# A change to a kernel

A Trainium2 kernel in raw Bass. Each change is traced through the code before it is run; then its result is given, and at the end why.

## The inputs

From the reference program:

~~~python
kernel_name = 'mk_xattn_ffn_d2_seqx_r8_f35d84'
~~~

The reference program's inputs, by name, type and shape:

~~~text
x: float32 [32, 128, 128]
ctx_1024: float32 [32, 77, 128]
L0_xattn_Wq: float32 [128, 128]
L0_xattn_bq: float32 [128]
L0_xattn_Wk: float32 [128, 128]
L0_xattn_bk: float32 [128]
L0_xattn_Wv: float32 [128, 128]
L0_xattn_bv: float32 [128]
L0_xattn_Wo: float32 [128, 128]
L0_xattn_bo: float32 [128]
L0_ffn_Wg: float32 [128, 16]
L0_ffn_w1: float32 [16, 128, 512]
L0_ffn_w2: float32 [16, 512, 128]
L1_ffn_W_up: float32 [512, 128]
L1_ffn_W_down: float32 [128, 512]
L1_ffn_W_q: float32 [512, 128]
L1_ffn_keys: float32 [4, 64, 2, 64]
L1_ffn_down_embed: float32 [512, 128]
L1_ffn_up_embed: float32 [512, 128]
~~~

## The kernel

This version passes the check below. Parts that the changes do not touch are left out, as marked.

~~~python
from contextlib import ExitStack
import numpy as np
import concourse.bass as bass
from concourse import mybir
F32 = mybir.dt.float32
BF16 = mybir.dt.bfloat16
U32 = mybir.dt.uint32
ALU = mybir.AluOpType
ACT = mybir.ActivationFunctionType
AXX = mybir.AxisListType.X
P = 128
D = 128
NT = 32
# ... lines 14 to 22 left out
NE = 16
CAP = NT * P // NE
F = 512
FC = F // P
NBUF = 4
HP = 4
NK = 64
TOP = 8
PE_N = 512
XI = PE_N // NK
LATE = 4
SUMS = TOP + (TOP - 1) * LATE
DENSE = XI * NK
WIDE = DENSE + SUMS
HD = 1
# ... lines 38 to 40 left out
class Steps:
    def __init__(self, eng, sem):
        self.eng, self.sem, self.n = eng, sem, 0
    def turn(self):
        self.eng.sem_clear(self.sem)
        self.n = 0
    def mark(self, ins):
        ins.then_inc(self.sem, 1)
        self.n += 1
        return self.n
    def need(self, n):
        self.eng.wait_ge(self.sem, n)
    def __call__(self, ins):
        self.need(self.mark(ins))
def program(nc, a):
    with ExitStack() as ctx:
        def sb(name, shape, dt=F32):
            return ctx.enter_context(nc.sbuf_tensor(f"{name}_sb", shape, dt))
        def sem(name):
            return ctx.enter_context(nc.semaphore(name))
        bank = [ctx.enter_context(nc.psum_tensor(f"bank{n}", [P, 512], F32)) for n in range(8)]
        two = range(2)
        x_all = sb("x_all", [P, NT, D])
        ctx_nat = sb("ctx_nat", [TK, NT, D])
        ctx_t = sb("ctx_t", [P, NT, TK])
        ident = sb("ident", [P, P])
        head_mask = sb("head_mask", [P, KA])
        before = sb("before", [P, P], BF16)
# ... lines 69 to 75 left out
        vv = [arena[:, p, :].rearrange("p (h w) -> p h w", h=HP) for p in two]
        pp = [arena[:, 2 + p, :].rearrange("p (h w) -> p h w", h=HP) for p in two]
# ... lines 78 to 93 left out
        w_down_t = sb("w_down_t", [P, FC, D])
        down_t = sb("down_t", [P, PE_N])
        up_e = sb("up_e", [P, FC, D])
        wq1 = sb("wq1", [P, HP, D])
        keys1 = sb("keys1", [P, HP, NK])
        z1 = sb("z1", [P, 2 * HP * NK])
# ... lines 100 to 132 left out
        w2 = [sb(f"w2_{b}", [P, FC, D]) for b in range(NBUF)]
        made_row = [sb(f"made_row{p}", [P, BT], U32) for p in two]
        yg = [sb(f"yg{p}", [P, BT, D]) for p in two]
        sc = [sb(f"sc{p}", [P, BT, TK]) for p in two]
        cmax = [sb(f"cmax{p}", [P, BT]) for p in two]
# ... lines 138 to 156 stand in the diff
        consts, pool_steps, dve_steps = sem("consts"), sem("pool_steps"), sem("dve_steps")
        x_in = [sem(f"x_in{p}") for p in two]
        zeroed = sem("zeroed")
        z_mm, z_ready = sem("z_mm"), sem("z_ready")
        (stat1_ready, rstd1_ready, stat2_ready, rstd2_ready, xn_ready, xnt_mm, xnt_ready, kv_mm, km_ready, vm_ready, g_mm, g_ready, u_mm, u_ready,
         sc_mm, shift_ready, exp_ready, attn_ready, at_mm, at_ready, o_mm, x1_ready, xh_ready, xht_mm, xht_ready,
         lg_mm, lshift_ready, lexp_ready, oh_ready, carry_ready, loc_mm, loc_read, rows_ready) = map(sem, (
            "stat1_ready rstd1_ready stat2_ready rstd2_ready xn_ready xnt_mm xnt_ready kv_mm km_ready vm_ready g_mm g_ready u_mm u_ready "
            "sc_mm shift_ready exp_ready attn_ready at_mm at_ready o_mm x1_ready xh_ready xht_mm xht_ready "
            "lg_mm lshift_ready lexp_ready oh_ready carry_ready loc_mm loc_read rows_ready").split())
# ... lines 167 to 170 left out
        xet_mm, xet_ready, h_mm, h_lo, h_hi, y_mm, y_ready = map(sem, "xet_mm xet_ready h_mm h_lo h_hi y_mm y_ready".split())
        y_out = [sem(f"y_out{p}") for p in two]
        made_row_ready = sem("made_row_ready")
        gathered = [sem(f"gathered{p}") for p in two]
        (x2_ready, cstat2_ready, crstd2_ready, cstat3_ready, crstd3_ready, cxn_ready, cxnt_mm, cxnt_ready, csc_mm, cmax_ready, cexp_ready, cpt_mm,
# ... lines 176 to 189 stand in the diff
            eng.dma_start(w1[b][:, :], a["w1"][bass.ds(e, 1), :, :].rearrange("o m f -> m (o f)")).then_inc(w_in[b], 16)
            eng.dma_start(w2[b][:, :, :], a["w2"][bass.ds(e, 1), :, :].rearrange("o (c f) m -> f (o c) m", c=FC)
                          ).then_inc(w_in[b], 16)
        x_rows = a["x"].rearrange("b t d -> t b d")
        out_rows = a["out"].rearrange("b t d -> t b d")
        def begin(eng, sems, by=1):
            for s in sems:
                eng.sem_inc(s, by)
# ... lines 198 to 201 left out
        def _(sp):
            begin(sp, (*x_in, *xe_in, *y_out, *xt_in), 16)
            def load_blocks(i):
                for p in two:
                    sp.wait_ge(x_in[p], 16 + 32 * i)
                    sp.dma_start(x_all[:, bass.ds(i * TT + p * BT, BT), :],
                                 x_rows[:, bass.ds(i * TT + p * BT, BT), :]).then_inc(x_in[p], 16)
                    sp.dma_start(ctx_t[:, bass.ds(i * TT + p * BT, BT), :],
                                 a["ctx_t"][:, bass.ds(i * TT + p * BT, BT), :]).then_inc(x_in[p], 16)
# ... lines 211 to 213 left out
            sp.dma_start(keys1[:, :, :], a["keys"]).then_inc(wts_z, 16)
# ... lines 215 to 229 left out
            def experts(i, more):
                for b in range(NBUF):
                    if more:
                        sp.wait_ge(xet_mm, 1 + NBUF * i + b + 1)
                        load_slots(i + 1, b)
                    sp.wait_ge(y_ready, 1 + NBUF * i + b + 1)
# ... lines 236 to 244 left out
            def load_d(i):
                for p in two:
                    sp.wait_ge(up_mm, 1 + 2 * i)
# ... lines 248 to 250 left out
            def store_d(i):
                for p in two:
                    sp.wait_ge(x4_ready, 1 + 2 * i + p + 1)
                    sp.dma_start(out_rows[:, bass.ds(i * 2 + p, 1), :],
                                 x_all[:, bass.ds(i * 2 + p, 1), :]).then_inc(stored[p], 16)
            sp.wait_ge(xt3_ready, 1 + 2)
            load_d(0)
            load_d(1)
            sp.wait_ge(xt3_ready, 1 + NB)
# ... lines 260 to 264 left out
            for p in two:
                sp.wait_ge(stored[p], 16 * (NT // 2))
        @block.gpsimd
        def _(pool):
# ... lines 269 to 293 left out
            def root(ready, dst, src, less_mean, bias, done):
                pool.wait_ge(*ready)
                step(pool.tensor_tensor(dst, src, minus_half[:, :], ALU.pow))
                pool.tensor_tensor(bias, less_mean, dst, ALU.mult).then_inc(done, 1)
# ... lines 298 to 332 left out
            def gathers(i, p, first=False):
                if not first:
                    pool.wait_ge(x2_ready, 2 * i + p)
                pool.tensor_copy(made_row[p][:, :], gather_row[:, bass.ds(i * TT + p * BT, BT)]).then_inc(made_row_ready, 1)
# ... lines 337 to 346 left out
            for p in two:
                gathers(0, p, first=True)
# ... lines 349 to 351 left out
            with pool.Fori(0, NI - 2) as i:
                step.turn()
                gathers(i + 2, 0)
                roots_c2(i + 1)
                gathers(i + 2, 1)
                roots_c3(i)
# ... lines 358 to 385 stand in the diff
                act.dma_start(t, src).then_inc(wts_kv, 16)
            for t, src in ((wq[:, :], a["wq"]), (wo_t[:, :], a["wo_t"]), (bq[:, :], a["bq"].rearrange("(e o) -> e o", o=1)),
                           (wg[:, :], a["wg"]),
                           (bo_rows[:, :], a["bo"].rearrange("(o e) -> o e", o=1).broadcast_to([KA, D]))):
                act.dma_start(t, src).then_inc(wts_a, 16)
            def copy(done, dst, src):
                act.activation(dst, src, ACT.Copy).then_inc(done, 1)
            def normalise(i, p, dst, scale, bias, done):
                for t in range(BT):
                    ins = act.activation(dst[:, t, :], x_all[:, bass.ds(i * TT + p * BT + t, 1), :].rearrange("p o d -> p (o d)"),
# ... lines 396 to 401 left out
            def turn(i, j, more):
# ... lines 403 to 415 left out
                if i is not None:
                    for p in two:
                        act.wait_ge(shift_ready, 2 * i + p + 1)
                        act.activation(attn[p][:, :, :], attn[p][:, :, :], ACT.Exp, scale=DH ** -0.5).then_inc(exp_ready, 1)
# ... lines 420 to 427 left out
                if j is not None:
                    act.wait_ge(lshift_ready, j + 1)
                    act.activation(lexp[:, :, :], lexp[:, :, :], ACT.Exp).then_inc(lexp_ready, 1)
# ... lines 431 to 438 left out
            with act.Fori(0, NE // NBUF) as i:
                def slots_out(b):
                    act.wait_ge(h_mm, 1 + NBUF * i + max(b - 1, 0))
                    act.wait_ge(xet_mm, 1 + NBUF * i + b + 1)
                    copy(xet_ready, xe_t[b % 2][:, :], bank[b % 2][:, 0:CAP])
                def relu_lo(b):
                    act.wait_ge(y_mm, 1 + NBUF * i + max(b - 1, 0))
                    act.wait_ge(h_mm, 1 + NBUF * i + b + 1)
# ... lines 447 to 458 left out
            def last_tokens_out(j):
                for p in two:
                    act.wait_ge(xt3_mm, 2 * j + p + 1)
                    copy(xt3_ready, x3_t[:, bass.ds(j * TT + p * BT, BT), :],
                         bank[4 * p][:, :].rearrange("p (b t) -> p b t", b=BT))
            def turn(i, j, more):
                if i is not None:
                    for p in two:
                        act.wait_ge(cxnt_mm, 2 * i + p + 1)
                        copy(cxnt_ready, xn_t[p][:, :, :], bank[4 * p][:, :].rearrange("p (b t) -> p b t", b=BT))
                if i is not None:
                    for p in two:
                        act.wait_ge(cmax_ready, 2 * i + p + 1)
                        for t in range(BT):
                            ins = act.activation(sc[p][:, t, :], sc[p][:, t, :], ACT.Exp, bias=cmax[p][:, t:t + 1],
                                                 accum_out=csum[p][:, t:t + 1])
                        ins.then_inc(cexp_ready, 1)
                    for p in two:
                        act.wait_ge(cpt_mm, 2 * i + p + 1)
                        copy(cpt_ready, p_t[p][:, :, :], bank[4 * p + 2][0:TK, :].rearrange("p (b t) -> p b t", b=BT))
                if more:
                    tokens(i + 1)
                if j is not None:
                    last_tokens_out(j)
            tokens(0)
            turn(0, None, True)
            with act.Fori(1, NI - 1) as i:
                turn(i, i - 1, True)
# ... lines 487 to 552 stand in the diff
                    pe.wait_ge(x_in[p], 16 + 32 * i + 32)
                    if i is not FIRST:
                        pe.wait_ge(shift_ready, 2 * i - 2 + p + 1)
                    kv = bank[4 * p][:, :].rearrange("p (v b k) -> p v b k", v=2, b=BT)
                    pe.matmul(kv[:, 0], wk_t[:, :], ctx_t[:, bass.ds(i * 2 * BT + p * BT, BT), 0:KA], start=True, stop=True)
                    pe.matmul(kv[:, 1], wv_t[:, :], ctx_t[:, bass.ds(i * 2 * BT + p * BT, BT), 0:KA], start=True, stop=True).then_inc(kv_mm, 1)
            def scores(i):
                for p in two:
                    pe.wait_ge(xn_ready, 2 * i + p + 1)
                    if i is not FIRST:
                        pe.wait_ge(xnt_ready, 2 * i)
                        pe.wait_ge(loc_read, i)
                    for t in range(BT):
                        ins = pe.transpose(bank[4 * p + 2][:, t * P:(t + 1) * P], xn[p][:, t, :], ident[:, :])
                    ins.then_inc(xnt_mm, 1)
                for p in two:
                    pe.wait_ge(km_ready, 2 * i + p + 1)
                    pe.wait_ge(x1_ready, 1 + 2 * i)
                    kf = km[p][:, :, :].rearrange("p b k -> p (b k)")
                    pe.matmul(bank[4 * p + 1][:, 0:BT * KA], wq[:, :], kf, start=True, stop=True)
                    pe.matmul(bank[4 * p + 1][0:1, BT * KA:2 * BT * KA], bq[:, :], kf, start=True, stop=True).then_inc(g_mm, 1)
                for p in two:
                    pe.wait_ge(xnt_ready, 2 * i + p + 1)
                    pe.wait_ge(g_ready, 2 * i + p + 1)
                    pe.wait_ge(vm_ready, 2 * i + p + 1)
                    pe.matmul(bank[4 * p][:, 0:BT * KA], ones_row[:, :], ck[p][:, :, :].rearrange("o b k -> o (b k)"),
                              start=True, stop=False)
                    for t in range(BT):
                        ins = pe.matmul(bank[4 * p][:, t * KA:(t + 1) * KA], xn_t[p][:, t, :], gk[p][:, t, :],
                                        start=False, stop=t == BT - 1)
                    ins.then_inc(sc_mm, 1)
            def values(i):
                for p in two:
                    pe.wait_ge(vm_ready, 2 * i + p + 1)
                    pe.wait_ge(at_ready, 1 + 2 * i)
# ... lines 588 to 597 left out
            def attention(i, p):
                pe.wait_ge(at_ready, 1 + 2 * i + p + 1)
# ... lines 600 to 602 left out
            def tokens_t(j, last=False):
                for p in two:
                    pe.wait_ge(xh_ready, 2 * j + p + 1)
                    if last:
                        pe.wait_ge(loc_read, 1 + j)
# ... lines 608 to 619 left out
            def places(j):
# ... lines 621 to 627 left out
                pe.wait_ge(carry_ready, 1 + j)
                pe.matmul(o.rearrange("p (b e) -> p b e", b=TT), ones_bf[:, :],
                          carry[:, :].unsqueeze(1).broadcast_to([P, TT, NE]), start=False, stop=True).then_inc(loc_mm, 1)
            FIRST = 0
# ... lines 632 to 641 left out
            def turn(i, more):
                scores(i)
                tokens_t(i - 1)
                values(i)
                logits(i - 1)
                probabilities_t(i)
                attention(i, 0)
                places(i - 1)
                attention(i, 1)
                if more:
                    keys_values(i + 1)
# ... lines 653 to 657 left out
            for s in two:
                for h in range(HP):
                    c, lo = s * 2 + h // 2, (h % 2) * NK
# ... lines 661 to 668 left out
            with pe.Fori(0, NE // NBUF) as i:
                def slots_t(b):
                    pe.wait_ge(xe_in[b], 16 + 16 * i + 16)
                    pe.wait_ge(xet_ready, 1 + NBUF * i + max(b - 1, 0))
                    for s in two:
                        ins = pe.transpose(bank[b % 2][:, s * P:(s + 1) * P], xe[b][:, s, :], ident[:, :])
                    ins.then_inc(xet_mm, 1)
                def hidden(b):
                    pe.wait_ge(w_in[b], 32 * i + 32)
                    pe.wait_ge(xet_ready, 1 + NBUF * i + b + 1)
                    for c in range(FC):
                        ins = pe.matmul(bank[2 + 2 * (b % 2) + c // 2][:, (c % 2) * CAP:(c % 2 + 1) * CAP],
                                        w1[b][:, c * P:(c + 1) * P], xe_t[b % 2][:, :], start=True, stop=True)
                    ins.then_inc(h_mm, 1)
                def make(b):
                    pe.wait_ge(h_lo, NBUF * i + b + 1)
                    pe.wait_ge(h_hi, NBUF * i + b + 1)
                    pe.wait_ge(y_ready, 1 + NBUF * i + max(b - 1, 0))
# ... lines 687 to 690 left out
                    ins.then_inc(y_mm, 1)
# ... lines 692 to 701 left out
            pe.wait_ge(y_ready, 1 + NE)
            pe.wait_ge(ctx_in, 16)
            def scores(i):
                for p in two:
                    pe.wait_ge(cxn_ready, 2 * i + p + 1)
                    if i is not FIRST:
                        pe.wait_ge(xt3_ready, 2 * i - 1)
                    for t in range(BT):
                        ins = pe.transpose(bank[4 * p][:, t * P:(t + 1) * P], xn[p][:, t, :], ident[:, :])
                    ins.then_inc(cxnt_mm, 1)
                for p in two:
                    pe.wait_ge(cxnt_ready, 2 * i + p + 1)
                    for t in range(BT):
                        ins = pe.matmul(bank[4 * p + 1][:, t * TK:(t + 1) * TK], xn_t[p][:, t, :],
                                        ctx_t[:, bass.ds(i * 2 * BT + p * BT + t, 1), :].rearrange("d o k -> d (o k)"),
                                        start=True, stop=True)
                    ins.then_inc(csc_mm, 1)
            def attention(i):
# ... lines 720 to 724 left out
                for p in two:
                    pe.wait_ge(cpt_ready, 1 + 2 * i + p + 1)
                    pe.wait_ge(x3_ready, 1 + 2 * i)
# ... lines 728 to 732 left out
            def tokens_t(j, last=False):
                for p in two:
                    pe.wait_ge(cxh_ready, 2 * j + p + 1)
                    if last:
                        pe.wait_ge(h1_ready, 1 + 2)
                    else:
                        pe.wait_ge(cxnt_ready, 2 * j + 4)
                    for t in range(BT):
                        ins = pe.transpose(bank[4 * p][:, t * P:(t + 1) * P], xh[p][:, t, :], ident[:, :])
                    ins.then_inc(xt3_mm, 1)
            scores(FIRST)
            attention(FIRST)
            with pe.Fori(1, NI) as i:
                scores(i)
# ... lines 747 to 761 stand in the diff
                    pe.wait_ge(h1_ready, 1 + 2 * i)
                    for c in range(FC):
# ... lines 764 to 805 stand in the diff
            def tile(i, p, t):
                return bass.ds(i * 2 * BT + p * BT + t, 1)
            def x_tile(i, p, t):
                return x_all[:, tile(i, p, t), :].rearrange("p o d -> p (o d)")
            def statistics(i, done, mv, ve, nm):
# ... lines 811 to 818 left out
                dve.tensor_scalar(ve[:, :], mv[:, :, 1], EPS, None, ALU.add).then_inc(done, 1)
# ... lines 820 to 825 left out
            def keys_values(i):
                for p in two:
                    dve.wait_ge(kv_mm, 2 * i + p + 1)
                    kv = bank[4 * p][:, :].rearrange("p (v b k) -> p v b k", v=2, b=BT)
                    for v, (dst, bias, done) in enumerate(((km, bk, km_ready), (vm, bv, vm_ready))):
                        dve.scalar_tensor_tensor(out=dst[p][:, :, :], in0=kv[:, v], scalar=bias[:, 0:1],
                                                 in1=head_mask[:, :].unsqueeze(1).broadcast_to([P, BT, KA]),
                                                 op0=ALU.add, op1=ALU.mult).then_inc(done, 1)
            def values(i):
                for p in two:
                    dve.wait_ge(u_mm, 2 * i + p + 1)
                    dve.scalar_tensor_tensor(out=uv[p][:, :, :], in0=bo_rows[:, :].unsqueeze(1).broadcast_to([KA, BT, D]),
                                             scalar=1.0 / HEADS_A,
                                             in1=bank[4 * p + 3][0:KA, :].rearrange("p (b d) -> p b d", b=BT),
                                             op0=ALU.mult, op1=ALU.add).then_inc(u_ready, 1)
            def shift(i, p):
# ... lines 842 to 845 left out
                dve.tensor_tensor(attn[p][:, :, :].rearrange("p b (j h) -> p b j h", j=KJ), s,
                                  m.unsqueeze(2).broadcast_to([P, BT, KJ, HEADS_A]), ALU.subtract).then_inc(shift_ready, 1)
            def divide(i, p):
# ... lines 849 to 853 left out
                dve.tensor_tensor(s, s, m.unsqueeze(2).broadcast_to([P, BT, KJ, HEADS_A]), ALU.mult).then_inc(attn_ready, 1)
            def add_attention(i):
                for p in two:
                    dve.wait_ge(o_mm, 2 * i + p + 1)
                    dve.tensor_tensor(x_all[:, blk(i, p), :], x_all[:, blk(i, p), :],
                                      bank[4 * p + 1][:, :].rearrange("p (b d) -> p b d", b=BT), ALU.add).then_inc(x1_ready, 1)
                hold(dve, x1_ready, 1 + 2 * i + 2)
                statistics(i, stat2_ready, mv2, ve2, nm2)
            def choices(j):
# ... lines 863 to 867 left out
                dve.tensor_tensor(lexp[:, :, :], logit[:, :, :], lmax[:, :, 0:1].broadcast_to([P, TT, NE]),
                                  ALU.subtract).then_inc(lshift_ready, 1)
# ... lines 870 to 873 left out
                dve.tensor_tensor(onehot[:, :, :], iota_e[:, :].unsqueeze(1).broadcast_to([P, TT, NE]),
                                  eidx[:, :].unsqueeze(2).broadcast_to([P, TT, NE]), ALU.is_equal).then_inc(oh_ready, 1)
            def rows(j):
# ... lines 877 to 879 left out
                summed = step.mark(dve.tensor_reduce(ohsum[:, :], onehot[:, :, :].rearrange("p b e -> p e b"), AXX, ALU.add))
                dve.tensor_tensor(place[:, :, :], onehot[:, :, :],
                                  bank[2][:, 256:256 + TT * NE].rearrange("p (b e) -> p b e", b=TT),
                                  ALU.mult).then_inc(loc_read, 1)
                step.need(summed)
                dve.tensor_tensor(carry[:, :], carry[:, :], ohsum[:, :], ALU.add).then_inc(carry_ready, 1)
                dve.wait_ge(loc_read, 1 + j + 1)
                step(dve.tensor_reduce(loc[:, :], place[:, :, :], AXX, ALU.add))
                dve.wait_ge(carry_ready, 1 + j + 1)
# ... lines 889 to 895 left out
                dve.tensor_tensor(scatter_row[:, :], row_f[:, :], dump_row[:, tiles], ALU.add).then_inc(rows_ready, 1)
# ... lines 897 to 900 left out
            def turn(i, j, more):
                step.turn()
                if i is not None:
                    keys_values(i)
                if more:
                    statistics1(i + 1, after=i)
                if i is not None:
                    shift(i, 0)
                    shift(i, 1)
                    divide(i, 0)
                    divide(i, 1)
                    values(i)
                if j is not None:
                    choices(j)
                    rows(j)
                if i is not None:
                    add_attention(i)
            statistics1(0)
            dve.wait_ge(consts, 2)
            dve.wait_ge(wts_kv, 64)
            dve.wait_ge(wts_a, 16 * 5)
            turn(0, None, True)
            with dve.Fori(1, NI - 1) as i:
                turn(i, i - 1, True)
# ... lines 925 to 932 stand in the diff
                    dve.wait_ge(y_mm, 1 + NBUF * i + max(b - 1, 0))
                    dve.wait_ge(h_mm, 1 + NBUF * i + b + 1)
                    dve.tensor_scalar(he[b % 2][:, 2:4, :], bank[3 + 2 * (b % 2)][:, :].rearrange("p (c s) -> p c s", c=2),
                                      0.0, None, ALU.max).then_inc(h_hi, 1)
                def rows_out(b):
                    dve.wait_ge(y_mm, 1 + NBUF * i + b + 1)
                    dve.wait_ge(y_out[b % 2], 16 + 32 * i + 16 * (b // 2))
                    dve.tensor_copy(ye[b % 2][:, :, :], bank[6 + b % 2][:, 0:CAP].rearrange("p (s d) -> p s d", s=2)
                                    ).then_inc(y_ready, 1)
# ... lines 942 to 948 left out
            def combine(i, p):
# ... lines 950 to 953 left out
                ins.then_inc(x2_ready, 1)
# ... lines 955 to 957 left out
            def last_tokens(j):
                dve.wait_ge(crstd3_ready, j + 1)
                for p in two:
# ... lines 961 to 964 left out
                    ins.then_inc(cxh_ready, 1)
            def maximum(i, p):
# ... lines 967 to 971 left out
                dve.tensor_reduce(cmax[p][:, :], sc[p][:, :, :], AXX, ALU.max, negate=True).then_inc(cmax_ready, 1)
            def add_attention(i):
# ... lines 974 to 976 left out
                for p in two:
# ... lines 978 to 981 left out
                    ins.then_inc(x3_ready, 1)
                hold(dve, x3_ready, 1 + 2 * i + 2)
                statistics(i, cstat3_ready, mv2, ve2, nm2)
            def turn(i, j, more):
                step.turn()
                for p in two:
                    if more:
                        combine(i + 1, p)
                    maximum(i, p)
                if more:
                    combined_statistics(i + 1)
                if j is not None:
                    last_tokens(j)
                add_attention(i)
            for p in two:
                combine(0, p)
            combined_statistics(0)
            turn(0, None, True)
# ... lines 1000 to 1108 stand in the diff
    i = {name: np.asarray(value) for name, value in inputs.items()}
    keys = i["L1_ffn_keys"].transpose(2, 0, 3, 1)
    keys = keys.reshape(2, HP // 2, 2 * NK, NK).reshape(HP, P, NK).transpose(1, 0, 2)
    arrays = {
        "x": i["x"], "ctx": i["ctx_1024"], "ctx_t": i["ctx_1024"].transpose(2, 0, 1),
# ... lines 1114 to 1116 left out
        "w_up_t": i["L1_ffn_W_up"].T, "w_down_t": i["L1_ffn_W_down"].T, "w_q": i["L1_ffn_W_q"], "keys": keys,
        "down_t": i["L1_ffn_down_embed"].T, "up_e": i["L1_ffn_up_embed"],
# ... lines 1119 to 1121 left out
    args = {name: nc.dram_tensor(name, value.shape, F32, kind="ExternalInput").ap() for name, value in arrays.items()}
    args["out"] = nc.dram_tensor("out", (NT, P, D), F32, kind="ExternalOutput").ap()
    args["slots"] = nc.dram_tensor("slots", (DUMP + NT * P, D), F32, kind="Internal").ap()
    args["made"] = nc.dram_tensor("made", (NE * CAP, D), F32, kind="Internal").ap()
    program(nc, args)
    return run_bass_kernel_spmd(nc, [arrays], core_ids=[0]).results[0]["out"]
~~~

## The check

Each version is built for the chip and then run in the instruction-level simulator with its race detector on. The run must end, and the outputs must be finite and agree with the reference within bounds. A version can fail by a data race, a semaphore race, a deadlock, NaN or inf, wrong values, a read of memory that it has not written, or a refusal by the build. The simulator fills memory that was never written with NaN and refuses most reads of bytes that still belong to an earlier tile.

## Change 1, to the kernel above

~~~diff
--- before.py
+++ after.py
@@ -138,19 +138,16 @@
         csum = [sb(f"csum{p}", [P, BT]) for p in two]
         p_t = [sb(f"p_t{p}", [TK, BT, P]) for p in two]
         x3_t = sb("x3_t", [P, NT, P])
-        sim_x = [sb(f"sim_x{p}", [P, HP, 2 * TOP + NK]) for p in two]
+        first = [sb(f"first{p}", [P, HP, 3 * TOP]) for p in two]
         sim_y = [sb(f"sim_y{p}", [P, HP, NK]) for p in two]
-        score = [sb(f"score{p}", [P, WIDE]) for p in two]
+        picked = [sb(f"picked{p}", [P, HP, WIDE]) for p in two]
         xt = [sb(f"xt{p}", [P, P]) for p in two]
         h1 = [sb(f"h1{p}", [P, FC, P]) for p in two]
-        top_y = [sb(f"top_y{p}", [P, HP, TOP]) for p in two]
-        most = [sb(f"most{p}", [P, HP]) for p in two]
         near = [sb(f"near{p}", [P, HP, 3 * TOP]) for p in two]
         pair = [sb(f"pair{p}", [P, HP, SUMS]) for p in two]
         best = [sb(f"best{p}", [P, HP, TOP]) for p in two]
         bexp = [sb(f"bexp{p}", [P, HP, TOP]) for p in two]
         bsum = [sb(f"bsum{p}", [P, HP]) for p in two]
-        tail = [sb(f"tail{p}", [P, 1]) for p in two]
         w_t = [sb(f"w_t{p}", [P, FC, P]) for p in two]
         wts_kv, wts_a, wts_d, wts_z, ctx_in = map(sem, "wts_kv wts_a wts_d wts_z ctx_in".split())
         held = sem("held")
@@ -176,14 +173,20 @@
          cpt_ready, co_mm, x3_ready) = map(sem, (
             "x2_ready cstat2_ready crstd2_ready cstat3_ready crstd3_ready cxn_ready cxnt_mm cxnt_ready csc_mm cmax_ready cexp_ready cpt_mm "
             "cpt_ready co_mm x3_ready").split())
-        (down_mm, xt3_mm, xt3_ready, cxh_ready, sim_mm, sim_ready, score_mm, score_ready, up_mm, h1_ready, near_ready, vv_ready,
-         best_ready, pp_ready, pp_own_ready, masked_ready, weigh_dve, weigh_pool, silu_ready, tail_ready, wt_mm,
+        (down_mm, xt3_mm, xt3_ready, cxh_ready, sim_mm, sim_ready, score_mm, up_mm, h1_ready, near_ready, vv_ready,
+         best_ready, bexp_ready, norm_ready, pp_ready, picked_ready, weighed, silu_ready, tail_ready, wt_mm,
          out_mm, x4_ready) = map(sem, (
-            "down_mm xt3_mm xt3_ready cxh_ready sim_mm sim_ready score_mm score_ready up_mm h1_ready near_ready vv_ready "
-            "best_ready pp_ready pp_own_ready masked_ready weigh_dve weigh_pool silu_ready tail_ready wt_mm "
+            "down_mm xt3_mm xt3_ready cxh_ready sim_mm sim_ready score_mm up_mm h1_ready near_ready vv_ready "
+            "best_ready bexp_ready norm_ready pp_ready picked_ready weighed silu_ready tail_ready wt_mm "
             "out_mm x4_ready").split())
         xt_in = [sem(f"xt_in{p}") for p in two]
         wt_ready = [sem(f"wt_ready{p}") for p in two]
+        def sims(p):
+            return bank[4 * p + 1][:, :].rearrange("p (s h k) -> p s h k", s=2, h=HP)
+        def top_y(p):
+            return sims(p)[:, 0][:, :, 0:TOP]
+        def most(p):
+            return sims(p)[:, 0][:, :, TOP]
         stored = [sem(f"stored{p}") for p in two]
         block = ctx.enter_context(nc.Block())
         def load_expert(eng, e, b):
@@ -358,28 +361,24 @@
             roots_c2(NI - 1)
             roots_c3(NI - 2)
             roots_c3(NI - 1)
-            def sums(i):
-                for p in two:
-                    pool.wait_ge(near_ready, 2 * i + p + 1)
-                    pool.tensor_tensor(vv[p][:, :, 0:DENSE].rearrange("p h (i j) -> p h i j", i=XI),
-                                       near[p][:, :, 2 * TOP:3 * TOP].unsqueeze(3).broadcast_to([P, HP, XI, NK]),
-                                       sim_y[p][:, :, :].unsqueeze(2).broadcast_to([P, HP, XI, NK]),
-                                       ALU.add).then_inc(vv_ready, 1)
-            def weigh_p(j):
-                for p in two:
-                    pool.wait_ge(score_ready, 1 + 2 * j + p + 1)
-                    pool.wait_ge(masked_ready, 2 * j + p + 1)
-                    pool.tensor_tensor(pp[p][:, HD:HP, :], pp[p][:, HD:HP, :],
-                                       score[p][:, :].unsqueeze(1).broadcast_to([P, HP - HD, WIDE]),
-                                       ALU.mult).then_inc(weigh_pool, 1)
-            sums(0)
-            with pool.Fori(1, NT // 2) as i:
-                weigh_p(i - 1)
-                sums(i)
-            weigh_p(NT // 2 - 1)
+            def sums(i, p):
+                pool.wait_ge(near_ready, 2 * i + p + 1)
+                pool.tensor_tensor(vv[p][:, :, 0:DENSE].rearrange("p h (i j) -> p h i j", i=XI),
+                                   near[p][:, :, 2 * TOP:3 * TOP].unsqueeze(3).broadcast_to([P, HP, XI, NK]),
+                                   sim_y[p][:, :, :].unsqueeze(2).broadcast_to([P, HP, XI, NK]),
+                                   ALU.add).then_inc(vv_ready, 1)
+            def weigh(i, p):
+                pool.wait_ge(pp_ready, 2 * i + p + 1)
+                pool.wait_ge(picked_ready, 1 + 2 * i + p + 1)
+                pool.tensor_tensor(pp[p][:, :, :], pp[p][:, :, :], picked[p][:, :, :], ALU.mult).then_inc(weighed, 1)
+            with pool.Fori(0, NT // 2) as i:
+                sums(i, 0)
+                sums(i, 1)
+                weigh(i, 0)
+                weigh(i, 1)
         @block.scalar
         def _(act):
-            begin(act, (wt_ready[1], at_ready, xet_ready, cpt_ready, score_ready, h1_ready, xt3_ready))
+            begin(act, (*wt_ready, at_ready, xet_ready, cpt_ready, h1_ready, xt3_ready))
             for t, name in ((wk_t, "wk_t"), (wv_t, "wv_t")):
                 act.dma_start(t[:, :], a[name]).then_inc(wts_kv, 16)
             for t, src in ((bk[:, :], a["bk"].rearrange("(e o) -> e o", o=1)), (bv[:, :], a["bv"].rearrange("(e o) -> e o", o=1))):
@@ -487,66 +486,51 @@
             turn(NI - 1, NI - 2, False)
             def similarities(i, p):
                 act.wait_ge(sim_mm, 2 * i + p + 1)
-                both = bank[4 * p + 1][:, :].rearrange("p (s h k) -> p s h k", s=2, h=HP)
-                act.activation(sim_x[p][:, :, 2 * TOP:], both[:, 0], ACT.Copy)
-                copy(sim_ready, sim_y[p][:, :, :], both[:, 1])
+                act.activation(first[p][:, :, 2 * TOP:3 * TOP], sims(p)[:, 0, :, NK - XI:NK], ACT.Copy)
+                copy(sim_ready, sim_y[p][:, :, :], sims(p)[:, 1])
             def hidden(i, p):
                 act.wait_ge(up_mm, 1 + 2 * i + p + 1)
-                act.wait_ge(down_mm, 1 + 2 * i)
                 act.activation(h1[p][:, :, :], bank[4 * p][:, :].rearrange("p (c t) -> p c t", c=FC), ACT.Silu
                                ).then_inc(h1_ready, 1)
-            def silus_own(j, p):
-                act.wait_ge(weigh_dve, 2 * j + p + 1)
-                act.activation(pp[p][:, 0:HD, :], pp[p][:, 0:HD, :], ACT.Silu)
-            def silus(j, p):
-                act.wait_ge(weigh_pool, 2 * j + p + 1)
-                for h in range(HD, HP):
+            def exps(i, p):
+                act.wait_ge(best_ready, 1 + 2 * i + p + 1)
+                act.activation(bexp[p][:, :, :], best[p][:, :, :], ACT.Exp).then_inc(bexp_ready, 1)
+                act.wait_ge(vv_ready, 2 * i + p + 1)
+                act.activation(pp[p][:, :, :], vv[p][:, :, :], ACT.Exp).then_inc(pp_ready, 1)
+            def silus(i, p):
+                act.wait_ge(norm_ready, 2 * i + p + 1)
+                act.wait_ge(weighed, 2 * i + p + 1)
+                for h in range(HP):
                     ins = act.activation(pp[p][:, h, :], pp[p][:, h, :], ACT.Silu, scale=bsum[p][:, h:h + 1])
                 ins.then_inc(silu_ready, 1)
-            def score_out(i, p):
-                act.wait_ge(score_mm, 2 * i + p + 1)
-                act.activation(score[p][:, 0:PE_N], bank[4 * p + 2][:, :], ACT.Copy)
-                copy(score_ready, score[p][:, PE_N:WIDE], bank[4 * p + 2][:, PE_N - 1:PE_N].broadcast_to([P, SUMS]))
-            def exps(i, p):
-                act.wait_ge(best_ready, 2 * i + p + 1)
-                act.activation(bexp[p][:, :, :], best[p][:, :, :], ACT.Exp)
-                act.wait_ge(vv_ready, 2 * i + p + 1)
-                act.activation(pp[p][:, HD:HP, :], vv[p][:, HD:HP, :], ACT.Exp).then_inc(pp_ready, 1)
-                act.activation(pp[p][:, 0:HD, :], vv[p][:, 0:HD, :], ACT.Exp).then_inc(pp_own_ready, 1)
-            def turn(i, j):
-                if i is not None:
-                    similarities(i, 0)
+            def weights_out(i, p):
+                act.wait_ge(wt_mm, 2 * i + p + 1)
+                copy(wt_ready[p], w_t[p][:, :, :], bank[4 * p][:, :].rearrange("p (c t) -> p c t", c=FC))
+            def ahead(i):
+                similarities(i, 0)
+                similarities(i, 1)
+                hidden(i, 0)
+                hidden(i, 1)
+            def turn(i, j, more):
+                exps(i, 0)
                 if j is not None:
-                    silus_own(j, 0)
-                    silus(j, 0)
-                if i is not None:
-                    similarities(i, 1)
-                if j is not None:
-                    silus_own(j, 1)
-                if j is not None:
-                    silus(j, 1)
-                if i is not None:
-                    hidden(i, 0)
-                    hidden(i, 1)
-                for p in two:
-                    if j is not None:
-                        act.wait_ge(wt_mm, 2 * j + p + 1)
-                        if p == 1:
-                            act.activation(w_t[1][:, :, :], bank[5][:, :].rearrange("p (c t) -> p c t", c=FC), ACT.Copy
-                                           ).then_inc(wt_ready[1], 1)
-                    if i is not None:
-                        exps(i, p)
-                        if p == 0:
-                            score_out(i, 0)
-                            score_out(i, 1)
-            turn(0, None)
+                    weights_out(j, 1)
+                exps(i, 1)
+                if more:
+                    ahead(i + 1)
+                silus(i, 0)
+                weights_out(i, 0)
+                silus(i, 1)
+            ahead(0)
             last_tokens_out(NI - 1)
-            with act.Fori(1, NT // 2) as i:
-                turn(i, i - 1)
-            turn(None, NT // 2 - 1)
+            turn(0, None, True)
+            with act.Fori(1, NT // 2 - 1) as i:
+                turn(i, i - 1, True)
+            turn(NT // 2 - 1, NT // 2 - 2, False)
+            weights_out(NT // 2 - 1, 1)
         @block.tensor
         def _(pe):
-            begin(pe, (xet_mm, h_mm, y_mm, up_mm, down_mm))
+            begin(pe, (xet_mm, h_mm, y_mm, up_mm))
             pe.wait_ge(consts, 1)
             def keys_values(i):
                 for p in two:
@@ -747,15 +731,14 @@
                 attention(i)
                 tokens_t(i - 1)
             pe.wait_ge(wts_d, 64)
-            def keys_and_scores(i):
+            def keys(i):
                 for p in two:
                     pe.wait_ge(xt_in[p], 32 + 16 * i)
-                    if i is not FIRST:
-                        pe.wait_ge(sim_ready, 2 * i)
-                        pe.wait_ge(wt_ready[p], i)
+                    pe.wait_ge(best_ready, 1 + 2 * i - 2 + p + 1 if i is not FIRST else 1)
                     pe.matmul(bank[4 * p + 1][:, :], xt[p][:, :], z1[:, :], start=True, stop=True).then_inc(sim_mm, 1)
-                for p in two:
-                    pe.wait_ge(score_ready, 1 + 2 * i)
+            def scores(i):
+                for p in two:
+                    pe.wait_ge(picked_ready, 1 + 2 * i - 2 + p + 1 if i is not FIRST else 1)
                     pe.matmul(bank[4 * p + 2][:, :], xt[p][:, :], down_t[:, :], start=True, stop=True).then_inc(score_mm, 1)
             def up(i):
                 for p in two:
@@ -764,42 +747,54 @@
                         ins = pe.matmul(bank[4 * p][:, c * P:(c + 1) * P], w_up_t[:, c * P:(c + 1) * P], xt[p][:, :],
                                         start=True, stop=True)
                     ins.then_inc(up_mm, 1)
-            def down(j):
-                for p in two:
-                    pe.wait_ge(h1_ready, 1 + 2 * j + p + 1)
-                    pe.wait_ge(x4_ready, 1 + 2 * j)
+            def down(i):
+                for p in two:
+                    pe.wait_ge(h1_ready, 1 + 2 * i + p + 1)
+                    pe.wait_ge(x4_ready, 1 + 2 * i - 2 + p + 1 if i is not FIRST else 1)
                     for c in range(FC):
-                        ins = pe.matmul(bank[4 * p + 3][:, 0:D], h1[p][:, c, :], w_down_t[:, c, :], start=c == 0, stop=False)
-                    ins.then_inc(down_mm, 1)
-            def back(j):
-                for p in two:
-                    pe.wait_ge(tail_ready, 2 * j + p + 1)
-                    for c in range(FC):
-                        for h in range(HP):
-                            ins = pe.matmul(bank[4 * p + 1][:, c * P:(c + 1) * P], pp[p][:, h, c * P:(c + 1) * P], ident[:, :],
-                                            is_transpose=True, start=h == 0, stop=h == HP - 1)
-                    ins.then_inc(wt_mm, 1)
-                for p in two:
-                    pe.wait_ge(wt_ready[p], 1 + j + 1)
-                    for c in range(FC):
-                        ins = pe.matmul(bank[4 * p + 3][:, 0:D], w_t[p][:, c, :], up_e[:, c, :], start=False, stop=c == FC - 1)
-                    ins.then_inc(out_mm, 1)
-            keys_and_scores(FIRST)
+                        pe.matmul(bank[4 * p + 3][:, 0:D], h1[p][:, c, :], w_down_t[:, c, :], start=c == 0, stop=False)
+            def back(j, p):
+                pe.wait_ge(tail_ready, 2 * j + p + 1)
+                for c in range(FC):
+                    for h in range(HP):
+                        n = P - 1 if c == FC - 1 and h > 0 else P
+                        ins = pe.matmul(bank[4 * p][0:n, c * P:(c + 1) * P], pp[p][:, h, c * P:c * P + n], ident[:, :],
+                                        is_transpose=True, start=h == 0, stop=h == HP - 1)
+                ins.then_inc(wt_mm, 1)
+                pe.wait_ge(wt_ready[p], 1 + j + 1)
+                for c in range(FC):
+                    ins = pe.matmul(bank[4 * p + 3][:, 0:D], w_t[p][:, c, :], up_e[:, c, :], start=False, stop=c == FC - 1)
+                ins.then_inc(out_mm, 1)
+            def ahead(i):
+                keys(i)
+                scores(i)
+                up(i)
+            def turn(i, more):
+                back(i - 1, 0)
+                back(i - 1, 1)
+                if more:
+                    keys(i + 1)
+                down(i)
+                if more:
+                    scores(i + 1)
+                    up(i + 1)
+            keys(FIRST)
+            scores(FIRST)
             pe.wait_ge(xt3_ready, 1 + 2 * (NI - 1))
             up(FIRST)
             tokens_t(NI - 1, last=True)
             pe.wait_ge(xt3_ready, 1 + NB)
             pe.wait_ge(x3_ready, 1 + NB)
-            with pe.Fori(1, NT // 2) as i:
-                keys_and_scores(i)
-                down(i - 1)
-                up(i)
-                back(i - 1)
-            down(NT // 2 - 1)
-            back(NT // 2 - 1)
+            down(FIRST)
+            ahead(1)
+            with pe.Fori(1, NT // 2 - 1) as i:
+                turn(i, True)
+            turn(NT // 2 - 1, False)
+            back(NT // 2 - 1, 0)
+            back(NT // 2 - 1, 1)
         @block.vector
         def _(dve):
-            begin(dve, (wt_ready[0], loc_read, x1_ready, carry_ready, y_ready, x3_ready, x4_ready, x2_ready))
+            begin(dve, (loc_read, x1_ready, carry_ready, y_ready, x3_ready, x4_ready, x2_ready, best_ready, picked_ready))
             step = Steps(dve, dve_steps)
             def blk(i, p):
                 return bass.ds(i * 2 * BT + p * BT, BT)
@@ -925,8 +920,11 @@
             turn(NI - 1, NI - 2, False)
             dve.wait_ge(z_mm, 2 * HP)
             for r in two:
-                dve.tensor_copy(z1[:, :].rearrange("p (c r k) -> p c r k", c=HP, r=2)[:, :, r],
-                                bank[1 + 4 * r][:, 0:HP * NK].rearrange("p (c k) -> p c k", c=HP)).then_inc(z_ready, 1)
+                put = z1[:, :].rearrange("p (c r k) -> p c r k", c=HP, r=2)[:, :, r]
+                made = bank[1 + 4 * r][:, 0:HP * NK].rearrange("p (c k) -> p c k", c=HP)
+                dve.tensor_copy(put[:, 0:2, 0:NK - XI], made[:, 0:2, XI:NK])
+                dve.tensor_copy(put[:, 0:2, NK - XI:NK], made[:, 0:2, 0:XI])
+                dve.tensor_copy(put[:, 2:4], made[:, 2:4]).then_inc(z_ready, 1)
             turn(None, NI - 1, False)
             with dve.Fori(0, NE // NBUF) as i:
                 def relu_hi(b):
@@ -1000,109 +998,86 @@
             with dve.Fori(1, NI - 1) as i:
                 turn(i, i - 1, True)
             turn(NI - 1, NI - 2, False)
-            def masks(j, p, between=None):
-                def mask(h):
-                    return dve.scalar_tensor_tensor(out=pp[p][:, h, :], in0=vv[p][:, h, :], scalar=best[p][:, h, TOP - 1:TOP],
-                                                    in1=pp[p][:, h, :], op0=ALU.is_ge, op1=ALU.mult)
-                dve.wait_ge(pp_ready, 2 * j + p + 1)
-                for h in range(HD, HP):
-                    ins = mask(h)
-                ins.then_inc(masked_ready, 1)
-                if between is not None:
-                    between()
-                summed = step.mark(dve.tensor_reduce(bsum[p][:, :], bexp[p][:, :, :], AXX, ALU.add))
-                dve.wait_ge(pp_own_ready, 2 * j + p + 1)
-                for h in range(HD):
-                    ins = mask(h)
-                masked = step.mark(ins)
-                step.need(summed)
-                step(dve.reciprocal(bsum[p][:, :], bsum[p][:, :]))
-                step.need(masked)
-                dve.wait_ge(score_ready, 1 + 2 * j + p + 1)
-                for h in range(HD):
-                    ins = dve.scalar_tensor_tensor(out=pp[p][:, h, :], in0=pp[p][:, h, :], scalar=bsum[p][:, h:h + 1],
-                                                   in1=score[p][:, :], op0=ALU.mult, op1=ALU.mult)
-                ins.then_inc(weigh_dve, 1)
-            def tail_sums(j, p):
-                dve.wait_ge(silu_ready, 2 * j + p + 1)
-                return step.mark(dve.tensor_reduce(tail[p][:, :], pp[p][:, :, DENSE:WIDE], mybir.AxisListType.XY, ALU.add))
-            def add_tails(p, summed):
-                step.need(summed)
-                dve.tensor_tensor(pp[p][:, 0, PE_N - 1:PE_N], pp[p][:, 0, PE_N - 1:PE_N], tail[p][:, :], ALU.add
-                                  ).then_inc(tail_ready, 1)
-            def weights_out(j):
-                dve.wait_ge(wt_mm, 2 * j + 1)
-                dve.tensor_copy(w_t[0][:, :, :], bank[1][:, :].rearrange("p (c t) -> p c t", c=FC)).then_inc(wt_ready[0], 1)
             def near_tops(i, p):
                 hold(dve, sim_ready, 2 * i + p + 1)
                 for h in range(HP):
-                    ins = dve.max(sim_x[p][:, h, TOP:2 * TOP], sim_x[p][:, h, 2 * TOP + XI:])
-                others = step.mark(ins)
+                    ins = dve.max(first[p][:, h, TOP:2 * TOP], sims(p)[:, 0, h, 0:NK - XI])
+                step(ins)
                 for h in range(HP):
-                    ins = dve.max(top_y[p][:, h, :], sim_y[p][:, h, :])
-                step.need(others)
+                    ins = dve.max(top_y(p)[:, h, :], sims(p)[:, 1, h, :])
                 for h in range(HP):
-                    ins = dve.max(sim_x[p][:, h, 0:TOP], sim_x[p][:, h, TOP:2 * TOP + XI])
+                    ins = dve.max(first[p][:, h, 0:TOP], first[p][:, h, TOP:3 * TOP])
                 step(ins)
-                step(dve.tensor_tensor(most[p][:, :], sim_x[p][:, :, 0], top_y[p][:, :, 0], ALU.add))
-                dve.tensor_tensor(near[p][:, :, :], sim_x[p][:, :, 0:3 * TOP],
-                                  most[p][:, :].unsqueeze(2).broadcast_to([P, HP, 3 * TOP]), ALU.subtract
-                                  ).then_inc(near_ready, 1)
-            def pair_sums(i, p):
+                step(dve.tensor_tensor(most(p), first[p][:, :, 0], top_y(p)[:, :, 0], ALU.add))
+                dve.tensor_tensor(near[p][:, :, :], first[p][:, :, :], most(p).unsqueeze(2).broadcast_to([P, HP, 3 * TOP]),
+                                  ALU.subtract).then_inc(near_ready, 1)
+            def best_pairs(i, p):
                 dve.wait_ge(near_ready, 2 * i + p + 1)
-                for dst, at in ((pair[p][:, :, :], 0), (vv[p][:, :, DENSE:WIDE], TOP)):
-                    dve.tensor_tensor(dst[:, :, 0:TOP], near[p][:, :, at:at + 1].broadcast_to([P, HP, TOP]), top_y[p][:, :, :], ALU.add)
+                top = top_y(p)
+                for dst, at in ((vv[p][:, :, DENSE:WIDE], TOP), (pair[p][:, :, :], 0)):
+                    dve.tensor_tensor(dst[:, :, 0:TOP], near[p][:, :, at:at + 1].broadcast_to([P, HP, TOP]), top, ALU.add)
                     ins = dve.tensor_tensor(dst[:, :, TOP:SUMS].rearrange("p h (r c) -> p h r c", c=LATE),
                                             near[p][:, :, at + 1:at + TOP].unsqueeze(3).broadcast_to([P, HP, TOP - 1, LATE]),
-                                            top_y[p][:, :, 0:LATE].unsqueeze(2).broadcast_to([P, HP, TOP - 1, LATE]), ALU.add)
-                return step.mark(ins)
-            def best_pairs(p, summed):
-                step.need(summed)
+                                            top[:, :, 0:LATE].unsqueeze(2).broadcast_to([P, HP, TOP - 1, LATE]), ALU.add)
+                step(ins)
                 for h in range(HP):
                     ins = dve.max(best[p][:, h, :], pair[p][:, h, :])
                 ins.then_inc(best_ready, 1)
-            def turn(i, j, before_masks=None):
-                step.turn()
-                if i is not None:
-                    near_tops(i, 0)
-                    pairs = pair_sums(i, 0)
-                if j is not None:
-                    tail_sum = tail_sums(j, 0)
-                if i is not None:
-                    best_pairs(0, pairs)
-                if j is not None:
-                    add_tails(0, tail_sum)
-                if i is not None:
-                    near_tops(i, 1)
-                if j is not None:
-                    tail_sum = tail_sums(j, 1)
-                if i is not None:
-                    pairs = pair_sums(i, 1)
-                if j is not None:
-                    add_tails(1, tail_sum)
-                if i is not None:
-                    best_pairs(1, pairs)
-                if j is not None:
-                    weights_out(j)
-                if before_masks is not None:
-                    before_masks()
-                def finish():
-                    for p in two:
-                        dve.wait_ge(out_mm, 2 * j + p + 1)
-                        xs = x_all[:, bass.ds(2 * j + p, 1), :].rearrange("p o d -> p (o d)")
-                        dve.tensor_tensor(xs, xs, bank[4 * p + 3][:, 0:D], ALU.add).then_inc(x4_ready, 1)
-                if i is not None:
-                    masks(i, 0)
-                    masks(i, 1, between=finish if j is not None else None)
-                else:
-                    finish()
+            def pick(i, p):
+                got = bank[4 * p + 2]
+                dve.wait_ge(best_ready, 1 + 2 * i + p + 1)
+                dve.wait_ge(vv_ready, 2 * i + p + 1)
+                dve.wait_ge(score_mm, 2 * i + p + 1)
+                for lo, hi, scores in ((DENSE, WIDE, got[:, PE_N - 1:PE_N].broadcast_to([P, SUMS])), (0, DENSE, got[:, :])):
+                    for h in range(HP):
+                        ins = dve.scalar_tensor_tensor(out=picked[p][:, h, lo:hi], in0=vv[p][:, h, lo:hi],
+                                                       scalar=best[p][:, h, TOP - 1:TOP], in1=scores,
+                                                       op0=ALU.is_ge, op1=ALU.mult)
+                ins.then_inc(picked_ready, 1)
+            def norms(i, p):
+                dve.wait_ge(bexp_ready, 2 * i + p + 1)
+                step(dve.tensor_reduce(bsum[p][:, :], bexp[p][:, :, :], AXX, ALU.add))
+                dve.reciprocal(bsum[p][:, :], bsum[p][:, :]).then_inc(norm_ready, 1)
+            def tail(j, p):
+                dve.wait_ge(silu_ready, 2 * j + p + 1)
+                dve.tensor_reduce(pp[p][:, 0, PE_N - 1:PE_N], pp[p][:, :, PE_N - 1:WIDE], mybir.AxisListType.XY, ALU.add
+                                  ).then_inc(tail_ready, 1)
+            def result(j, p):
+                dve.wait_ge(out_mm, 2 * j + p + 1)
+                xs = x_all[:, bass.ds(2 * j + p, 1), :].rearrange("p o d -> p (o d)")
+                dve.tensor_tensor(xs, xs, bank[4 * p + 3][:, 0:D], ALU.add).then_inc(x4_ready, 1)
             def stage_c_last():
                 dve.wait_ge(xt3_mm, 2 * (NI - 1))
                 last_tokens(NI - 1)
-            turn(0, None, before_masks=stage_c_last)
-            with dve.Fori(1, NT // 2) as i:
-                turn(i, i - 1)
-            turn(None, NT // 2 - 1)
+            def turn(i, j, more, before_picks=None):
+                step.turn()
+                near_tops(i, 1)
+                if j is not None:
+                    tail(j, 1)
+                best_pairs(i, 0)
+                if before_picks is not None:
+                    before_picks()
+                pick(i, 0)
+                if j is not None:
+                    result(j, 0)
+                best_pairs(i, 1)
+                pick(i, 1)
+                norms(i, 0)
+                norms(i, 1)
+                if j is not None:
+                    result(j, 1)
+                if more:
+                    near_tops(i + 1, 0)
+                tail(i, 0)
+            step.turn()
+            near_tops(0, 0)
+            turn(0, None, True, before_picks=stage_c_last)
+            with dve.Fori(1, NT // 2 - 1) as i:
+                turn(i, i - 1, True)
+            turn(NT // 2 - 1, NT // 2 - 2, False)
+            tail(NT // 2 - 1, 1)
+            result(NT // 2 - 1, 0)
+            result(NT // 2 - 1, 1)
 def kernel(**inputs):
     from concourse import bacc
     from concourse.bass_utils import run_bass_kernel_spmd
~~~

### Trace

1. The diff in order.
   - Buffers: `sim_x`, `score`, `top_y`, `most`, `tail` go. `first` [P,4,24] and `picked` [P,4,548] come, two of each. `top_y(p)` and `most(p)` become views of `bank[4p+1]`.
   - Semaphores: `bexp_ready`, `norm_ready`, `picked_ready`, `weighed` come. `score_ready`, `pp_own_ready`, `masked_ready` and the two weigh semaphores go.
   - Pool: `sums` and `weigh`, all four heads.
   - ACT: `similarities`, `hidden` without its `down_mm` wait, `exps`, `silus`, `weights_out` for both p.
   - PE: `keys`, `scores`, `up`, `down`, `back`; the transposes move to `bank[4p]`, some with n=127.
   - DVE: z1 permutation, `near_tops`, `best_pairs`, `pick`, `norms`, `tail`, `result`.

2. Names and space. The new left-hand list and the string match in order. Per partition, the growth is 17536+768 bytes and the removal is 2560+4384+256+32+8, net +11064. The total cannot be formed, since many allocations are left out.

3. z1. Does the permutation keep the meaning? z1 is (c r k), viewed later as (s h k). c=0,1 are s=0, the x side. Positions 0..55 get keys 8..63, and 56..63 get keys 0..7. `first[..., 16:24]` copies 56..63, the eight dense rows. The max over 0:56 gives the others' top 8, and the max over `first[8:24]` gives the overall top 8. The y side is copied straight. `z_ready` still rises once per r, on the last of three in-order copies. Values agree.

4. PSUM scratch. Does `top_y` destroy live scores? ACT has read the bank before `sim_ready`. The maxes over `sims[0, h, 0:56]` are stepped before `top_y` overwrites columns 0..7. The y maxes read s=1. `most` writes column 8, already dead. Each DVE instruction has one PSUM tensor input: `first`+`top_y`, `first`-`most`, `near`+`top`, `vv` with `scores`. The Trainium skill's PSUM page allows one, and the fp32 writes satisfy its 4-byte rule.

5. Reuse of `bank[4p+1]`. `keys(1)` waits best_ready 2+p; the begin gives 1, `best_pairs(0,0)` 2 and `best_pairs(0,1)` 3. For i=8 it waits 16+p, for i=15 30+p, each the previous round's own p. `best_pairs` steps its `top` reads before the max that increments, so the bank is free. `bank[4p+2]` is guarded alike by picked_ready.

6. `bank[4p]` now holds both `up` and the transposes. Can `back(i-1,0)` overwrite `up(i)` before `hidden(i,0)` reads it? Before its transposes `back` waits only tail_ready. `tail` waits silu_ready, and ACT emits `ahead(i)`, with both `hidden`, before `silus(i-1,0)`. ACT is strict FIFO by the Trainium skill's TensorE material, and the semaphore rides the later instruction. So the read is over. The other way, `up(i+1)` follows `back(i-1,p)`, whose wait `wt_ready[p] >= 1+j+1` covers `weights_out`. For `up(1)`, xt3_ready 1+NB covers the last tokens and h1_ready 3 covers hidden(0).

7. The removed `down_mm` wait guarded `h1`. `hidden(i+1,p)` waits up_mm for round i+1, and PE emits `down(i)` before `up(i+1)`, also in the prologue `down(FIRST)`, `ahead(1)`. Matmuls complete in program order, so the reads of `h1` have ended.

8. `pp[p]`: may `exps(i+1,p)` write while the transposes of round i read? For p=0, `weights_out(i,0)` waited wt_mm 2i+1 at the end of turn i. For p=1, `weights_out(j,1)` stands before `exps(i,1)`. Closed.
   `picked[p]` and `best[p]`: `tail(i,p)` precedes `pick(i+1,p)` and `best_pairs(i+1,p)`; it waits silu_ready, behind `weighed`. `bexp`: norm_ready is waited before `silus`. `bsum`: `tail` precedes the next `norms`.
   `near[0]` for i+1: `pick(i,0)` waited vv_ready. `sim_y`: ACT waited vv_ready in both exps. `vv` dense: Pool waited pp_ready and picked_ready for both p. `vv` tail: silu_ready.

9. `w_t[p]`: `weights_out(i,p)` waits wt_mm, after the round i-1 product in PE order. `bank[4p+3]`: `down(i)` waits x4_ready 2i+p, that is `result(i-1,p)`, after `back(i-1,p)`. The bits stay set between `down(i)` and `back(i)` since no other start hits that bank. `xt`: the load waits up_mm 1+2i, and keys and scores precede `up`. The SP loop itself is left out.

10. Cycles. Round j: DVE `near_tops(j,1)` needs similarities from ACT turn j-1. `tail(j-1,1)` needs `silus(j-1,1)`, which follows `weights_out(j-1,0)`, fed by `tail(j-1,0)`, the end of DVE turn j-1. `best_pairs(j,0)` frees `exps(j,0)`. `weights_out(j-1,1)` is fed by `back(j-1,1)`. `result(j-1,0)` needs `back(j-1,0)`. `best_pairs(j,1)` and the picks feed `exps(j,1)`, `keys(j+1)`, `scores(j+1)`. `norms` need both exps. `result(j-1,1)` feeds `down(j)`, then `up(j+1)`, `hidden(j+1)`, `silus(j,0)`, `tail(j,0)`. Acyclic.
    Trip 0: `near_tops` and `best_pairs(0,0)` run, then `stage_c_last`. ACT `ahead(0)` needs only `up(0)`, which PE issues before `tokens_t(last)`. Last trip: `tail(15,1)` → `back(15,1)` → `weights_out(15,1)` → `result`. No stall.

11. Step semaphore. Every new `step(...)` waits its own increment, so each `step.turn()` clears a settled semaphore. The prologue `near_tops(0,0)` lies between two such clears. Begins: `wt_ready[p]` is begun and raised by ACT alone; the PE waits 1+j+1. `best_ready` and `picked_ready` belong to DVE.

12. Tail arithmetic. `tail` sums columns 511..547 of all heads into head 0's column 511. `back` for c=3 takes all 128 columns for h=0 and 384..510 for h=1..3, so row 127 receives the sum once. The out shape [127,128] matches a 127-column stationary slice. The first transpose's start covers all four quadrants and sets the bits, and three fp32 ones add on rows 0..126. Is row 127 left open, as its only write has stop=False? The Trainium skill states `last_mm` acts as 0x0, so the data is right; a stricter simulator check on group ends is not shown. In `tail` the output overlaps the input's first element, whose read precedes the final sum's write.

13. Mask algebra. Before: exp·mask, times score and 1/sum, then Silu. Now: exp·(mask·score), Silu with scale 1/sum. Same product. `near` subtracts the maximum, so exp stays finite for unmasked entries too.

14. Forecast. No ordering gap, cycle or value change was found. The riskiest new access is the reuse of `bank[4p]` by the transposes, closed by `hidden(i)` preceding `silus(i-1,0)` on ACT and by tail_ready. Residual doubts are the 127-row group end and the unseen space total. A pass is the likely result.

Verdict before the run: it passes the check (chance of passing: 80 in 100).

### Result

The version passed the check. It also gave the right result on a Trainium2 chip.

## Why change 1 passed

A near version failed with a data race:

~~~text
PsumBankConflict: PSUM bank conflict (core 0): Activation READ(bank0) and the earlier PE WRITE(bank0) both use PSUM bank 0, partitions 0-31, and nothing orders them: the earlier instruction is PE instruction #692 and engine Activation is only synchronized with PE instructions through #680.
Prior Instruction I-2171 :  PE Matmult out=[dt.float32@bank0_set+384:[[512, 128], [1, 128]]] in=[dt.float32@xt0_sb_set:[[128, 128], [1, 128]], dt.float32@w_up_t_sb_set+384:[[512, 128], [1, 128]]] start_tensor_calc=True stop_tensor_calc=True tile_size=(128, 128) tile_position=(0, 0)  update:S[up_mm]++1
[cut]
~~~

From that version to this one:

~~~diff
--- before.py
+++ after.py
@@ -779,6 +779,8 @@
                     scores(i + 1)
                     up(i + 1)
-            ahead(FIRST)
+            keys(FIRST)
+            scores(FIRST)
             pe.wait_ge(xt3_ready, 1 + 2 * (NI - 1))
+            up(FIRST)
             tokens_t(NI - 1, last=True)
             pe.wait_ge(xt3_ready, 1 + NB)
@@ -1001,12 +1003,9 @@
                 for h in range(HP):
                     ins = dve.max(first[p][:, h, TOP:2 * TOP], sims(p)[:, 0, h, 0:NK - XI])
-                others = step.mark(ins)
-                step.need(others)
+                step(ins)
                 for h in range(HP):
                     ins = dve.max(top_y(p)[:, h, :], sims(p)[:, 1, h, :])
-                tops = step.mark(ins)
                 for h in range(HP):
                     ins = dve.max(first[p][:, h, 0:TOP], first[p][:, h, TOP:3 * TOP])
-                step.need(tops)
                 step(ins)
                 step(dve.tensor_tensor(most(p), first[p][:, :, 0], top_y(p)[:, :, 0], ALU.add))
~~~

The easiest break is the handover of `bank[4 * p]` between stages. There ACT's `last_tokens_out` copies transposed tokens out of `bank[4 * p]`, and `up(FIRST)` then writes that bank. The only wait printed inside `up` is `pe.wait_ge(h1_ready, 1 + 2 * i)`. For trip 0 it asks for 1, which `begin(act, ...)` already gives, so it orders nothing.

The passing version puts `pe.wait_ge(xt3_ready, 1 + 2 * (NI - 1))` between `scores(FIRST)` and `up(FIRST)`. With the begin of 1, that count means every copy of blocks 0 to NI-2 is done. `keys` and `scores` use banks 1, 5, 2 and 6, so they can stay ahead of it.

The near version ran `ahead(FIRST)`, with `up` inside, before that wait. Its message names a PE matmul from `w_up_t` into bank 0 at +384, which is c = 3 of `up` for p = 0, against a later-checked Activation read of bank 0. The reader is not printed; it is likely the block NI-2 copy in `last_tokens_out`. The rule comes from the message and the Trainium skill's PSUM page: two engines on one bank and quadrant must be ordered.

The return path holds too: `hidden(0, p)` waits up_mm, and `tokens_t(NI - 1, last=True)` is printed with a wait for `h1_ready` at 3.

The trace in hindsight. No step decided the real point. Step 6 treated `bank[4p]` for later rounds and for `up(1)`, but did not test `up(FIRST)` against ACT's copies of block NI-2, the place where the near version failed. Its reasons for the later rounds recount correctly.

Step 10 is false in "ACT `ahead(0)` needs only `up(0)`": `similarities` also waits `sim_mm` from `keys(FIRST)`, and `up(FIRST)` itself waits for `xt3_ready`. The absence of a cycle still stands.

The pass settles for the simulator the two doubts of steps 2 and 12: the space fits, and the 127-row transposes raise no complaint. The chip run gave the right result as well. Step 9 left the SP loop open because its lines are left out.

To carry over. When a first trip is hoisted across a stage boundary, check, bank by bank, that a wait whose count the begin increments do not already meet covers the other engine's reads of what the previous stage wrote there before the hoisted write.
